# A change to a kernel

A Trainium2 kernel in Tile for eight cores. Each change is traced through the code before it is run; then its result is given, and at the end why.

## The inputs

From the reference program:

~~~python
kernel_name = 'mk_seq_preln_d1_jaxref_r8_c0f5d7'
_drawn_inputs = setup_float32
def setup_float32(seed: int=0):
    np.random.seed(seed)
    _w = jnp.asarray
    def _L0_attn_setup():
        import jax, jax.numpy as jnp
        import numpy as np
        EPS = 1e-08
        def log_g(x):
            return jnp.where(x >= 0, jnp.log(jax.nn.relu(x) + 0.5 + EPS), -jax.nn.softplus(-x) + EPS)
        key = jax.random.key(0)
        k_x, k_w = jax.random.split(key)
        B, S, D, H = (8, 512, 128, 128)
        x_t = jax.random.normal(k_x, (B, S, D), dtype=jnp.float32)
        std = np.sqrt(2.0 / (5.0 * (3 * H)))
        W = jax.random.normal(k_w, (3 * H, D), dtype=jnp.float32) * std
        return {'x_t': x_t, 'W': W}
    _L0_attn_in = _L0_attn_setup()
    def _L0_ffn_setup():
        import jax, jax.numpy as jnp
        import numpy as np
        B, S, D, E, F = (2, 256, 128, 8, 512)
        key = jax.random.key(0)
        k1, k2, k3, k4 = jax.random.split(key, 4)
        x = jax.random.normal(k1, (B, S, D), dtype=jnp.float32)
        gate_w = jax.random.normal(k2, (E, D), dtype=jnp.float32) * 0.02
        w1 = jax.random.normal(k3, (E, D, F), dtype=jnp.float32) * 0.02
        w2 = jax.random.normal(k4, (E, F, D), dtype=jnp.float32) * 0.02
        return {'x': x, 'gate_w': gate_w, 'w1': w1, 'w2': w2}
    _L0_ffn_in = _L0_ffn_setup()
    _d = {'L0_attn_x_t': _L0_attn_in['x_t'], 'L0_attn_W': _L0_attn_in['W'], 'L0_ffn_gate_w': _L0_ffn_in['gate_w'], 'L0_ffn_w1': _L0_ffn_in['w1'], 'L0_ffn_w2': _L0_ffn_in['w2']}
    _x0 = _d['L0_attn_x_t']
    _d['L0_attn_x_t'] = jax.random.normal(jax.random.fold_in(jax.random.key(0), 1), (16, 256, 128), dtype=_x0.dtype)
    del _x0
    return _d
def setup_float32(seed=0):
    import zlib
    import numpy as np
    out = dict(_drawn_inputs(seed))
    spreads = {}
    factors = {}
    for name, (base, spread) in spreads.items():
        noise = np.random.default_rng([zlib.crc32(name.encode()), seed]).standard_normal(out[name].shape)
        drawn = base * np.exp(spread * noise) if base else spread * noise
        out[name] = jnp.asarray(drawn.astype(out[name].dtype))
    for name, factor in factors.items():
        out[name] = (out[name] * factor).astype(out[name].dtype)
    return out
def setup_inputs():
    return {k: jnp.asarray(v).astype(jnp.bfloat16) for k, v in setup_float32(0).items()}
~~~

## The kernel

This version passes the check below.

~~~python
import concourse.bass as bass
from concourse import mybir
from concourse.libnrt import PhysicalAddress
from concourse.replica_groups import get_dma_mask_from_physical, logical_to_physical_core_id
AF = mybir.ActivationFunctionType
OP = mybir.AluOpType
AX = mybir.AxisListType
BF = mybir.dt.bfloat16
F16 = mybir.dt.float16
F32 = mybir.dt.float32
U32 = mybir.dt.uint32
I32 = mybir.dt.int32
ET = mybir.EngineType
B, S, D, E, F = 16, 256, 128, 8, 512
T = 4
C = 64
NS = E * C
NX = D + E + 1
LN_EPS = 1e-05
EPS = 1e-08
def mask_to_root(arm, r):
    base = arm.logical - arm.logical % 8
    node = arm.node_id_4
    return get_dma_mask_from_physical(logical_to_physical_core_id(base + r, node), logical_to_physical_core_id(base, node))
def input_shard_spec():
    return {"L0_attn_x_t": (("core_a", "core_b", "hbm"), None, None)}
def kernel(tc, ins, outs):
    nc = tc.nc
    out = outs[0]
    x_in = ins["L0_attn_x_t"]
    w_in = ins["L0_attn_W"]
    gw_in = ins["L0_ffn_gate_w"]
    w1_in = ins["L0_ffn_w1"]
    w2_in = ins["L0_ffn_w2"]
    with (
        tc.sbuf_pool(name="const", bufs=1) as cp,
        tc.sbuf_pool(name="work", bufs=4) as wp,
        tc.tile_pool(name="psa", bufs=3, space=bass.MemoryType.PSUM) as psa,
        tc.tile_pool(name="psb", bufs=2, space=bass.MemoryType.PSUM) as psb,
        tc.tile_pool(name="psr", bufs=1, space=bass.MemoryType.PSUM) as psr,
        tc.tile_pool(name="psx", bufs=2, space=bass.MemoryType.PSUM) as psx,
    ):
        x = cp.tile([128, 2, 2, D], BF, name="x")
        w = cp.tile([128, 3, D], BF, name="w")
        gw = cp.tile([E, D], BF, name="gw")
        xv = x_in[:, :, :].rearrange("b (p j) d -> b p j d", j=2)
        nc.sync.dma_start(out=x[:, 0], in_=xv[0])
        nc.scalar.dma_start(out=x[:, 1], in_=xv[1])
        nc.sync.dma_start(out=w[:], in_=w_in[:, :].rearrange("(c p) d -> p c d", p=128))
        nc.scalar.dma_start(out=gw[:], in_=gw_in[:, :])
        w1 = cp.tile([128, E, F], BF, name="w1")
        w2 = cp.tile([128, E, 4, D], BF, name="w2")
        for e in range(0, E, 4):
            nc.sync.dma_start(out=w1[:, e : e + 4], in_=w1_in[e : e + 4, :, :].rearrange("e d f -> d e f"))
            nc.sync.dma_start(out=w2[:, e : e + 4], in_=w2_in[e : e + 4, :, :].rearrange("e (p c) d -> p e c d", c=4))
        eps = cp.tile([128, 1], F32, name="eps")
        mhalf = cp.tile([128, 1], F32, name="mhalf")
        onesb = cp.tile([128, 128], BF, name="onesb")
        ident = cp.tile([128, 128], BF, name="ident")
        identh = cp.tile([128, 128], F16, name="identh")
        aug = cp.tile([128, 2, NX], F32, name="aug")
        tri = cp.tile([128, 128], BF, name="tri")
        iota8 = cp.tile([128, 2, E], F32, name="iota8")
        base = cp.tile([1, 2, E], BF, name="base")
        iotas = cp.tile([128, NS], F16, name="iotas")
        iotap = cp.tile([128, 4], F32, name="iotap")
        every = [cp.tile([128, 8, 2, D], BF, name=f"every{b}") for b in range(2)]
        nc.vector.memset(onesb[:], 1.0)
        nc.vector.memset(eps[:], LN_EPS)
        nc.vector.memset(mhalf[:], -0.5)
        for i in range(2):
            nc.vector.memset(aug[:, i, D + E : NX], (-1.0 if i == 0 else 1.0) / D)
        nc.gpsimd.affine_select(out=ident[:], in_=onesb[:], compare_op=OP.is_equal, fill=0.0, base=0,
                                pattern=[[-1, 128]], channel_multiplier=1)
        nc.gpsimd.affine_select(out=tri[:], in_=onesb[:], compare_op=OP.is_gt, fill=0.0, base=0,
                                pattern=[[1, 128]], channel_multiplier=-1)
        nc.gpsimd.iota(iota8[:], pattern=[[0, 2], [1, E]], base=0, channel_multiplier=0, allow_small_or_imprecise_dtypes=True)
        nc.gpsimd.iota(base[:], pattern=[[0, 2], [C, E]], base=0, channel_multiplier=0, allow_small_or_imprecise_dtypes=True)
        nc.gpsimd.iota(iotas[:], pattern=[[1, NS]], base=0, channel_multiplier=0, allow_small_or_imprecise_dtypes=True)
        nc.gpsimd.iota(iotap[:], pattern=[[2 * C, 4]], base=0, channel_multiplier=1, allow_small_or_imprecise_dtypes=True)
        for b in range(2):
            nc.gpsimd.memset(every[b][:].bitcast(F32), 0.0)
        nc.gpsimd.tensor_copy(aug[:, 0, 0:D], ident[:])
        nc.gpsimd.tensor_copy(identh[:], ident[:])
        wT = cp.tile([128, 3, 128], BF, name="wT")
        st = cp.tile([128, 4, 6], F32, name="st")
        mv = cp.tile([128, 4, 2], F32, name="mv")
        sd = cp.tile([128, 4], F32, name="sd")
        rs = cp.tile([128, 4], F32, name="rs")
        xn = cp.tile([128, 4, D], BF, name="xn")
        xnT = [cp.tile([128, S], BF, name=f"xnT{b}") for b in range(2)]
        sp = [cp.tile([128, 2, S], F32, name=f"sp{b}") for b in range(2)]
        dd = [cp.tile([128, S], F32, name=f"d{b}") for b in range(2)]
        gsum = cp.tile([E, 1], F32, name="gsum")
        gm = cp.tile([E, 1], F32, name="gm")
        gwc = cp.tile([E, D], F32, name="gwc")
        xr = cp.tile([128, 4, 128], F32, name="xr")
        fg = [cp.tile([128, S], F32, name=f"fg{b}") for b in range(2)]
        sh = [cp.tile([128, S], F32, name=f"sh{b}") for b in range(2)]
        gg = [cp.tile([128, S], F32, name=f"gg{b}") for b in range(2)]
        v = [cp.tile([128, S], F32, name=f"v{b}") for b in range(2)]
        hT = [cp.tile([128, S], F32, name=f"hT{b}") for b in range(2)]
        res = [cp.tile([128, 2, D], BF, name=f"res{b}") for b in range(2)]
        m8 = [cp.tile([128, 2, 8], F32, name=f"m8{b}") for b in range(2)]
        i8 = [cp.tile([128, 2, 8], U32, name=f"i8{b}") for b in range(2)]
        mask = [cp.tile([128, 2, E], BF, name=f"mask{b}") for b in range(2)]
        prod = [cp.tile([128, 2, E], F32, name=f"prod{b}") for b in range(2)]
        slot = [cp.tile([128, 2], F32, name=f"slot{b}") for b in range(2)]
        slot16 = [cp.tile([128, 2], F16, name=f"slot16{b}") for b in range(2)]
        nm = [cp.tile([128, 2], F32, name=f"nm{b}") for b in range(2)]
        st2 = [[cp.tile([128, 6], F32, name=f"st2{b}{j}") for j in range(2)] for b in range(2)]
        va = [[cp.tile([128, 2], F32, name=f"va{b}{j}") for j in range(2)] for b in range(2)]
        vs = [[cp.tile([128, 1], F32, name=f"vs{b}{j}") for j in range(2)] for b in range(2)]
        rs2 = [[cp.tile([128, 1], F32, name=f"rs2{b}{j}") for j in range(2)] for b in range(2)]
        xc = [cp.tile([128, 2, D], BF, name=f"xc{b}") for b in range(2)]
        P = [cp.tile([128, 2, NS], BF, name=f"P{b}") for b in range(2)]
        xs = [[cp.tile([128, NS // n], BF, name=f"xs{b}{i}") for i in range(n)] for b, n in ((0, 2), (1, 1))]
        srow = [cp.tile([128, S], F16, name=f"srow{b}") for b in range(2)]
        PT = [[cp.tile([128, S], BF, name=f"PT{b}{q}") for q in range(4)] for b in range(2)]
        warm = cp.tile([128, 1], F32, name="warm")
        def stats(b):
            for j in range(2):
                nc.vector.bn_stats(st[:, 2 * b + j], x[:, b, j])
        def spread(b):
            for j in range(2):
                nc.vector.bn_aggr(mv[:, 2 * b + j], st[:, 2 * b + j])
            bs = slice(2 * b, 2 * b + 2)
            nc.scalar.activation(sd[:, bs], mv[:, bs, 1], AF.Sqrt, bias=eps[:])
        def inverse(b):
            bs = slice(2 * b, 2 * b + 2)
            nc.vector.reciprocal(rs[:, bs], sd[:, bs])
        def normed(b, j, eng, pn):
            t = 2 * b + j
            eng.tensor_scalar(xn[:, t], x[:, b, j], mv[:, t, 0:1], rs[:, t : t + 1], op0=OP.subtract, op1=OP.mult)
            nc.tensor.transpose(pn[:, j], xn[:, t], ident[:])
        def gates(b, pn):
            nc.vector.tensor_copy(xnT[b][:].rearrange("d (p j) -> d j p", j=2), pn[:])
            g = psa.tile([128, 2, S], F32, tag="pa", name="gfi")
            for c in range(2):
                nc.tensor.matmul(g[:, c], lhsT=wT[:, c], rhs=xnT[b][:], start=True, stop=True)
            nc.scalar.activation(sp[b][:], g[:], AF.Softplus, scale=-1.0)
        def drive(b, gh):
            nc.vector.scalar_tensor_tensor(gg[b][:], gh[b][:], 0.5 + EPS, sh[b][:], op0=OP.add, op1=OP.max)
        def weigh(b, eng):
            eng.scalar_tensor_tensor(v[b][:], fg[b][:], 1.0, gg[b][:], op0=OP.subtract, op1=OP.mult)
        def scan(b):
            nc.vector.tensor_tensor_scan(hT[b][:], fg[b][:], v[b][:], 0.0, op0=OP.mult, op1=OP.add)
        def add_state(b):
            for j in range(2):
                hj = hT[b][:].rearrange("d (p j) -> d j p", j=2)[:, j]
                nc.tensor.matmul(x1[b][:, j], lhsT=hj, rhs=aug[:, 1], start=False, stop=j == 1)
        def peak(b):
            for j in range(2):
                nc.vector.max(m8[b][:, j], x1[b][:, j, D : D + E])
        def moments(b, j):
            nc.vector.bn_stats(st2[b][j][:], x1[b][:, j, 0:D])
        def choose(b):
            for j in range(2):
                nc.vector.max_index(i8[b][:, j], m8[b][:, j], x1[b][:, j, D : D + E])
        def variance(b, j):
            nc.vector.bn_aggr(va[b][j][:], st2[b][j][:])
        def rstd(b, j):
            nc.vector.tensor_scalar(vs[b][j][:], va[b][j][:, 1:2], LN_EPS, None, op0=OP.add)
            nc.gpsimd.tensor_tensor(rs2[b][j][:], vs[b][j][:], mhalf[:], op=OP.pow)
        def onehot(b):
            nc.vector.tensor_tensor(mask[b][:], iota8[:], i8[b][:, :, 0:1].to_broadcast([128, 2, E]), op=OP.is_equal)
        t = {}
        def rank(b):
            rk = t["rk", b] = psr.tile([128, 2, E], F32, tag="pr", name="rk")
            nc.tensor.matmul(rk[:], lhsT=onesb[0:1, :], rhs=base[:], start=True, stop=False)
            nc.tensor.matmul(rk[:, 0], lhsT=tri[:], rhs=mask[b][:, 0], start=False, stop=False)
            nc.tensor.matmul(rk[:, 1], lhsT=onesb[:], rhs=mask[b][:, 0], start=False, stop=False)
            nc.tensor.matmul(rk[:, 1], lhsT=tri[:], rhs=mask[b][:, 1], start=False, stop=True)
        def centre(b):
            nc.scalar.copy(nm[b][:], x1[b][:, :, D + E])
            for j in range(2):
                nc.scalar.activation(xc[b][:, j], x1[b][:, j, 0:D], AF.Identity, bias=nm[b][:, j : j + 1])
        def pick(b):
            nc.vector.tensor_tensor(prod[b][:], mask[b][:], t["rk", b][:], op=OP.mult)
        def place(b):
            nc.vector.tensor_reduce(slot[b][:], prod[b][:], axis=AX.X, op=OP.add)
        def place16(b):
            nc.vector.tensor_copy(slot16[b][:], slot[b][:])
        def spread_slots(b):
            psl = t["psl", b] = psr.tile([128, 2, 128], F32, tag="pr", name="psl")
            for j in range(2):
                nc.tensor.matmul(psl[:, j], lhsT=slot16[b][:, j : j + 1].to_broadcast([128, 128]), rhs=identh[:], start=True, stop=True)
        def slotrow(b):
            nc.scalar.copy(srow[b][:], t["psl", b][:].rearrange("p t q -> p (t q)"))
        def sortmat(b, j):
            nc.vector.tensor_scalar(P[b][:, j], iotas[:], slot[b][:, j : j + 1], rs2[b][j][:], op0=OP.is_equal, op1=OP.mult)
        def gather(b, j):
            k = len(xs[b])
            n = NS // k
            for i in range(k):
                if j == 0:
                    t["xs", b, i] = psa.tile([128, n], F32, tag="pa", name="pxs")
            for i in range(k):
                nc.tensor.matmul(t["xs", b, i][:], lhsT=xc[b][:, j], rhs=P[b][:, j, i * n : (i + 1) * n], start=j == 0, stop=j == 1)
        def sorted_rows(b, i, eng):
            if eng is nc.scalar:
                eng.copy(xs[b][i][:], t["xs", b, i][:])
            else:
                eng.tensor_copy(xs[b][i][:], t["xs", b, i][:])
        def unsortmat(b, q):
            nc.vector.tensor_scalar(PT[b][q][:], srow[b][:], iotap[:, q : q + 1], None, op0=OP.is_equal)
        def up(b, q):
            h = t["h", b, q] = psa.tile([128, 2, 4, C], F32, tag="pa", name="h")
            for k in range(2):
                e = 2 * q + k
                n = E // len(xs[b])
                for c in range(4):
                    nc.tensor.matmul(h[:, k, c], lhsT=w1[:, e, c::4], rhs=xs[b][e // n][:, (e % n) * C : (e % n + 1) * C],
                                     start=True, stop=True)
        def act(b, q):
            g = t["g", b, q] = wp.tile([128, 2, 4, C], BF, name="g")
            nc.scalar.activation(g[:], t["h", b, q][:], AF.Gelu)
        def down(b, q):
            o = t["o", b, q] = psb.tile([128, D], F32, tag="pb", name="o")
            for c in range(4):
                for k in range(2):
                    nc.tensor.matmul(o[k * C : (k + 1) * C], lhsT=t["g", b, q][:, k, c], rhs=w2[:, 2 * q + k, c], start=c == 0, stop=c == 3)
        def outb(b, q):
            ob = t["ob", b, q] = wp.tile([128, D], BF, name="ob")
            nc.vector.tensor_copy(ob[:], t["o", b, q][:])
        def back(b, q):
            for j in range(2):
                nc.tensor.matmul(x1[b][:, j, 0:D], lhsT=PT[b][q][:, j * 128 : (j + 1) * 128], rhs=t["ob", b, q][:],
                                 start=False, stop=q == 3 and j == 1, skip_group_check=True)
        def result(b, eng):
            if eng is nc.scalar:
                eng.copy(res[b][:], x1[b][:, :, 0:D])
            else:
                eng.tensor_copy(res[b][:], x1[b][:, :, 0:D])
        def busy(n, pool=psb, tag="pb"):
            pb = pool.tile([128, 512], F32, tag=tag, name="busy")
            for _ in range(n):
                nc.tensor.matmul(pb[:], lhsT=ident[:], rhs=x[:].rearrange("p b j d -> p (b j d)"), start=True, stop=True)
        with tc.manual_schedule(engines={ET.PE, ET.Activation, ET.DVE}):
            pxr = psx.tile([128, 4, 128], BF, tag="px", name="pxr")
            for b in range(2):
                for j in range(2):
                    nc.tensor.transpose(pxr[:, 2 * b + j], x[:, b, j], ident[:])
            pw = psr.tile([128, 3, 128], BF, tag="pr", name="pw")
            for c in range(3):
                nc.tensor.transpose(pw[:, c], w[:, c], ident[:])
            pn = [psb.tile([128, 2, 128], BF, tag="pb", name="pn") for b in range(2)]
            stats(0)
            spread(0)
            stats(1)
            nc.scalar.copy(xr[:], pxr[:])
            inverse(0)
            spread(1)
            nc.scalar.copy(wT[:], pw[:])
            normed(0, 0, nc.vector, pn[0])
            normed(0, 1, nc.vector, pn[0])
            inverse(1)
            normed(1, 0, nc.vector, pn[1])
            normed(1, 1, nc.vector, pn[1])
            gates(0, pn[0])
            gates(1, pn[1])
            nc.vector.tensor_reduce(gsum[:], gw[:], axis=AX.X, op=OP.add)
            nc.vector.tensor_scalar(gm[:], gsum[:], 1.0 / D, None, op0=OP.mult)
            nc.vector.tensor_scalar(gwc[:], gw[:], gm[:], None, op0=OP.subtract)
            gh = [psb.tile([128, S], F32, tag="pb", name="gh") for b in range(2)]
            for b in range(2):
                nc.tensor.matmul(gh[b][:], lhsT=wT[:, 2], rhs=xnT[b][:], start=True, stop=True)
            pg = psr.tile([128, E], F32, tag="pr", name="pg")
            nc.tensor.transpose(pg[:], gwc[:], aug[0:E, 0, 0:E])
            busy(1, psa, "pa")
            nc.vector.tensor_copy(aug[:, 0, D : D + E], pg[:])
            nc.vector.tensor_scalar(aug[:, 1, 0 : D + E], aug[:, 0, 0 : D + E], -1.0, None, op0=OP.mult)
            for b in range(2):
                nc.vector.tensor_tensor(dd[b][:], sp[b][:, 0], sp[b][:, 1], op=OP.subtract)
            x1 = []
            for b in range(2):
                xl = psx.tile([128, 2, NX], F32, tag="px", name="x1")
                for j in range(2):
                    nc.tensor.matmul(xl[:, j], lhsT=xr[:, 2 * b + j], rhs=aug[:, 0], start=j == 0, stop=False)
                x1.append(xl)
            for b in range(2):
                nc.scalar.activation(sh[b][:], gh[b][:], AF.Sigmoid)
            for b in range(2):
                nc.scalar.activation(fg[b][:], dd[b][:], AF.Sigmoid, scale=-1.0)
            nc.scalar.activation(warm[:], eps[:], AF.Gelu)
            drive(0, gh)
            drive(1, gh)
            weigh(0, nc.vector)
            weigh(1, nc.vector)
            scan(0)
            scan(1)
            busy(2, psa, "pa")
            add_state(0)
            add_state(1)
            plan = [
                (19.90, peak, 0), (20.06, moments, 0, 0), (20.26, choose, 0), (20.41, variance, 0, 0), (20.49, moments, 0, 1),
                (20.68, onehot, 0), (20.77, rstd, 0, 0), (20.84, variance, 0, 1), (20.91, peak, 1), (21.06, rstd, 0, 1),
                (21.13, moments, 1, 0), (21.33, choose, 1), (21.48, pick, 0), (21.56, onehot, 1), (21.70, place, 0),
                (21.78, moments, 1, 1), (21.98, sortmat, 0, 0), (22.30, sortmat, 0, 1), (22.63, place16, 0),
                (22.70, variance, 1, 0), (22.78, variance, 1, 1), (22.85, pick, 1), (22.94, rstd, 1, 0), (23.00, rstd, 1, 1),
                (23.08, place, 1), (23.28, place16, 1), (23.70, sortmat, 1, 0), (24.02, unsortmat, 0, 0), (24.20, sortmat, 1, 1),
                (24.53, unsortmat, 0, 1), (24.73, unsortmat, 0, 2), (24.92, unsortmat, 0, 3), (25.16, sorted_rows, 1, 0, nc.vector),
                (25.83, outb, 0, 0), (26.10, outb, 0, 1), (26.30, unsortmat, 1, 0), (26.50, unsortmat, 1, 1), (26.70, unsortmat, 1, 2),
                (26.90, unsortmat, 1, 3), (27.40, outb, 0, 2), (27.70, outb, 0, 3), (28.60, result, 0, nc.vector),
                (28.95, outb, 1, 0), (29.20, outb, 1, 1), (29.60, outb, 1, 2), (29.80, outb, 1, 3), (30.50, result, 1, nc.scalar),
                (20.80, centre, 0), (22.10, centre, 1), (23.10, sorted_rows, 0, 0, nc.scalar), (23.37, sorted_rows, 0, 1, nc.scalar),
                (23.64, slotrow, 0), (24.00, act, 0, 0), (24.48, act, 0, 1), (24.96, act, 0, 2), (25.45, act, 0, 3),
                (25.93, slotrow, 1), (26.47, act, 1, 0), (26.95, act, 1, 1), (28.07, act, 1, 2), (28.55, act, 1, 3),
                (19.95, busy, 1), (20.97, rank, 0), (21.30, busy, 2), (21.85, rank, 1), (22.40, gather, 0, 0), (22.78, gather, 0, 1),
                (23.04, spread_slots, 0), (23.17, busy, 1), (23.50, up, 0, 0), (23.77, up, 0, 1), (24.03, up, 0, 2), (24.30, spread_slots, 1),
                (24.43, gather, 1, 0), (24.70, gather, 1, 1), (25.00, up, 0, 3), (25.37, down, 0, 0), (25.63, down, 0, 1),
                (26.00, up, 1, 0), (26.30, back, 0, 0), (26.43, up, 1, 1), (26.70, back, 0, 1), (26.94, down, 0, 2), (27.20, down, 0, 3),
                (27.60, up, 1, 2), (27.87, up, 1, 3), (28.10, back, 0, 2), (28.25, back, 0, 3), (28.50, down, 1, 0), (28.75, down, 1, 1),
                (29.03, down, 1, 2), (29.30, down, 1, 3), (29.70, back, 1, 0), (29.80, back, 1, 1), (29.90, back, 1, 2), (30.10, back, 1, 3),
            ]
            for _, stage, *args in sorted(plan, key=lambda p: p[0]):
                stage(*args)
        with tc.collective(replica_groups=[list(range(8))], shared_outs=[every[0][:], every[1][:]], sems=2) as cc:
            sems = cc.sems
            for arm in tc.SwitchCoreId([ET.Pool], n=256):
                me = arm.logical % 8
                if me == 0:
                    total = 0
                    for r in range(1, 8):
                        total += bin(mask_to_root(arm, r)).count("1")
                    cc.wait_entry_barrier(synchronizes=[every[0][:], every[1][:]])
                    for b in range(2):
                        cc.wait_inc(sems[b], total, acquire=[every[b][:]])
                else:
                    root = PhysicalAddress.from_phys(logical_to_physical_core_id(arm.logical - me, arm.node_id_4), node_id=arm.node_id_4)
                    for b in range(2):
                        cc.remote_dma(every[b][:, me], res[b][:], remote_sem=sems[b], pid=root.pnc, routing_id=root.rid,
                                      dma_engine_mask=mask_to_root(arm, me))
        ov = out[:, :, :].rearrange("(r b) (p j) d -> b p r j d", r=8, j=2)
        for b in range(2):
            eng = nc.sync if b == 0 else nc.scalar
            eng.dma_start(out=ov[b][:, 0], in_=res[b][:])
            eng.dma_start(out=ov[b][:, 1:4], in_=every[b][:, 1:4])
            eng.dma_start(out=ov[b][:, 4:8], in_=every[b][:, 4:8])
~~~

## The check

Each version is built for the chip and then run in the instruction-level simulator with its race detector on. The run must end, and the outputs must be finite and agree with the reference within bounds. A version can fail by a data race, a semaphore race, a deadlock, NaN or inf, wrong values, a read of memory that it has not written, or a refusal by the build. The simulator fills memory that was never written with NaN and refuses most reads of bytes that still belong to an earlier tile. Tile gives a tile its slot at its first write; tiles of one tag take their slots in the order in which the code first writes them, while other ready work may be reordered; a deadlock over slots is found when the kernel is built.

## Change 1, to the kernel above

~~~diff
--- before.py
+++ after.py
@@ -117,6 +117,7 @@
         xs = [[cp.tile([128, NS // n], BF, name=f"xs{b}{i}") for i in range(n)] for b, n in ((0, 2), (1, 1))]
         srow = [cp.tile([128, S], F16, name=f"srow{b}") for b in range(2)]
         PT = [[cp.tile([128, S], BF, name=f"PT{b}{q}") for q in range(4)] for b in range(2)]
+        most = cp.tile([1, 1], I32, name="most")
         warm = cp.tile([128, 1], F32, name="warm")
         def stats(b):
             for j in range(2):
@@ -166,17 +167,21 @@
             nc.vector.tensor_tensor(mask[b][:], iota8[:], i8[b][:, :, 0:1].to_broadcast([128, 2, E]), op=OP.is_equal)
         t = {}
         def rank(b):
-            rk = t["rk", b] = psr.tile([128, 2, E], F32, tag="pr", name="rk")
-            nc.tensor.matmul(rk[:], lhsT=onesb[0:1, :], rhs=base[:], start=True, stop=False)
+            rk = t["rk", b] = psr.tile([128, 4, E], F32, tag="pr", name="rk")
+            nc.tensor.matmul(rk[:, 0:2], lhsT=onesb[0:1, :], rhs=base[:], start=True, stop=False)
             nc.tensor.matmul(rk[:, 0], lhsT=tri[:], rhs=mask[b][:, 0], start=False, stop=False)
             nc.tensor.matmul(rk[:, 1], lhsT=onesb[:], rhs=mask[b][:, 0], start=False, stop=False)
-            nc.tensor.matmul(rk[:, 1], lhsT=tri[:], rhs=mask[b][:, 1], start=False, stop=True)
+            nc.tensor.matmul(rk[:, 1], lhsT=tri[:], rhs=mask[b][:, 1], start=False, stop=b == 0)
+            if b == 1:
+                for i in range(2):
+                    for j in range(2):
+                        nc.tensor.matmul(rk[:, 2 + i], lhsT=onesb[:], rhs=mask[i][:, j], start=False, stop=i + j == 2)
         def centre(b):
             nc.scalar.copy(nm[b][:], x1[b][:, :, D + E])
             for j in range(2):
                 nc.scalar.activation(xc[b][:, j], x1[b][:, j, 0:D], AF.Identity, bias=nm[b][:, j : j + 1])
         def pick(b):
-            nc.vector.tensor_tensor(prod[b][:], mask[b][:], t["rk", b][:], op=OP.mult)
+            nc.vector.tensor_tensor(prod[b][:], mask[b][:], t["rk", b][:, 0:2], op=OP.mult)
         def place(b):
             nc.vector.tensor_reduce(slot[b][:], prod[b][:], axis=AX.X, op=OP.add)
         def place16(b):
@@ -232,6 +237,39 @@
                 eng.copy(res[b][:], x1[b][:, :, 0:D])
             else:
                 eng.tensor_copy(res[b][:], x1[b][:, :, 0:D])
+        def largest():
+            nc.vector.tensor_reduce(most[:], t["rk", 1][0:1, 2:4].rearrange("p b e -> p (b e)"), axis=AX.X, op=OP.max)
+        def every_expert():
+            xa = cp.tile([128, 4, D], BF, name="xa")
+            xaT = cp.tile([128, 4, 128], BF, name="xaT")
+            mf = cp.tile([128, 4, E], F32, name="mf")
+            acc = cp.tile([128, 4, D], F32, name="acc")
+            for b in range(2):
+                for j in range(2):
+                    u = 2 * b + j
+                    nc.tensor.matmul(x1[b][:, j], lhsT=xr[:, u], rhs=aug[:, 0], start=j == 0, stop=False)
+                add_state(b)
+                nc.vector.tensor_copy(acc[:, 2 * b : 2 * b + 2], x1[b][:, :, 0:D])
+                nc.vector.tensor_copy(mf[:, 2 * b : 2 * b + 2], mask[b][:])
+                for j in range(2):
+                    u = 2 * b + j
+                    nc.vector.tensor_scalar(xa[:, u], xc[b][:, j], rs2[b][j][:], None, op0=OP.mult)
+                    pa = psb.tile([128, 128], BF, tag="pb", name="pa")
+                    nc.tensor.transpose(pa[:], xa[:, u], ident[:])
+                    nc.vector.tensor_copy(xaT[:, u], pa[:])
+            for e in range(E):
+                ga = wp.tile([128, 4, 4, 128], BF, name="ga")
+                for c in range(4):
+                    ha = psa.tile([128, 4, 128], F32, tag="pa", name="ha")
+                    nc.tensor.matmul(ha[:], lhsT=w1[:, e, c::4], rhs=xaT[:], start=True, stop=True)
+                    nc.scalar.activation(ga[:, c], ha[:], AF.Gelu)
+                for u in range(4):
+                    oa = psb.tile([128, D], F32, tag="pb", name="oa")
+                    for c in range(4):
+                        nc.tensor.matmul(oa[:], lhsT=ga[:, c, u], rhs=w2[:, e, c], start=c == 0, stop=c == 3)
+                    nc.vector.scalar_tensor_tensor(acc[:, u], oa[:], mf[:, u, e : e + 1], acc[:, u], op0=OP.mult, op1=OP.add)
+            for b in range(2):
+                nc.vector.tensor_copy(x1[b][:, :, 0:D], acc[:, 2 * b : 2 * b + 2])
         def busy(n, pool=psb, tag="pb"):
             pb = pool.tile([128, 512], F32, tag=tag, name="busy")
             for _ in range(n):
@@ -301,8 +339,8 @@
                 (23.08, place, 1), (23.28, place16, 1), (23.70, sortmat, 1, 0), (24.02, unsortmat, 0, 0), (24.20, sortmat, 1, 1),
                 (24.53, unsortmat, 0, 1), (24.73, unsortmat, 0, 2), (24.92, unsortmat, 0, 3), (25.16, sorted_rows, 1, 0, nc.vector),
                 (25.83, outb, 0, 0), (26.10, outb, 0, 1), (26.30, unsortmat, 1, 0), (26.50, unsortmat, 1, 1), (26.70, unsortmat, 1, 2),
-                (26.90, unsortmat, 1, 3), (27.40, outb, 0, 2), (27.70, outb, 0, 3), (28.60, result, 0, nc.vector),
-                (28.95, outb, 1, 0), (29.20, outb, 1, 1), (29.60, outb, 1, 2), (29.80, outb, 1, 3), (30.50, result, 1, nc.scalar),
+                (26.90, unsortmat, 1, 3), (27.40, outb, 0, 2), (27.70, outb, 0, 3), (23.32, largest),
+                (28.95, outb, 1, 0), (29.20, outb, 1, 1), (29.60, outb, 1, 2), (29.80, outb, 1, 3),
                 (20.80, centre, 0), (22.10, centre, 1), (23.10, sorted_rows, 0, 0, nc.scalar), (23.37, sorted_rows, 0, 1, nc.scalar),
                 (23.64, slotrow, 0), (24.00, act, 0, 0), (24.48, act, 0, 1), (24.96, act, 0, 2), (25.45, act, 0, 3),
                 (25.93, slotrow, 1), (26.47, act, 1, 0), (26.95, act, 1, 1), (28.07, act, 1, 2), (28.55, act, 1, 3),
@@ -315,6 +353,11 @@
             ]
             for _, stage, *args in sorted(plan, key=lambda p: p[0]):
                 stage(*args)
+            n = nc.values_load(most[0:1, 0:1], engines=[ET.PE, ET.Activation, ET.DVE], min_val=0, max_val=S)
+            with tc.If(n > 0, preferred_fallthrough_block=False):
+                every_expert()
+            result(0, nc.vector)
+            result(1, nc.scalar)
         with tc.collective(replica_groups=[list(range(8))], shared_outs=[every[0][:], every[1][:]], sems=2) as cc:
             sems = cc.sems
             for arm in tc.SwitchCoreId([ET.Pool], n=256):
~~~

### Trace

**Step 1. Hunks.**
- `most`: new [1, 1] I32 SBUF tile.
- `rank`: `rk` grows to [128, 4, E] (128 bytes, one bank, pool `psr`, tag `pr`, bufs 1). For b == 1, four further matmuls go into columns 2:4. `pick` reads 0:2.
- `largest` is new: DVE reads `rk` of b = 1 and writes `most`.
- `every_expert` is new: tiles `xa`, `xaT`, `mf`, `acc`, `ga`; PSUM `pa`, `oa` (tag `pb`), `ha` (tag `pa`); it rewrites `x1`.
- Plan: both `result` entries leave and `largest` enters at 23.32.
- Tail: `values_load`, `tc.If(n > 0)`, then both results.

**Step 2. The extra matmuls in `rank(1)`.** Do columns 2:4 accumulate on stale bytes? `rk[:, 0:2]` with `start=True` clears the written bits of the whole bank on all four quadrants, as the Trainium skill's PSUM page states. For i = 0, j = 0 the write to `rk[:, 2]` finds clear bits and overwrites; j = 1 adds. For i = 1 the same happens in `rk[:, 3]`. `stop=i + j == 2` is true only at i = 1, j = 1, and `stop=b == 0` keeps the group open until then. `mask[0]` (20.68) and `mask[1]` (21.56) are both written before 21.85. For b = 0 columns 2:4 stay unwritten, and `pick(0)` reads only 0:2. Every row of the result holds the counts, because `onesb` sums over all partitions.

**Step 3. Slot of `pr` against `largest`.** In the plan, the order of first writes is `rk` 0 (20.97), `rk` 1 (21.85), `psl` 0 (23.04), `psl` 1 (24.30), all in one slot. `rk` 1 used to have its last reader at 22.85; now it is `largest` at 23.32, later in code than the first write of `psl` 0. Is this a cycle? PE stops at `spread_slots(0)` until DVE finishes `largest`. DVE work in between:
- `rstd` 1 0 and 1 1 need `va`.
- `place` 1 needs `prod[1]`.
- `place16` 1 needs `slot[1]`.

Earlier DVE work, back to `sortmat` 0 1, needs `rs2` from Pool and `slot[0]`. `variance` 1 needs `st2`, from `x1`. None needs `psl` 0, `busy` at 23.17 or `up`. ACT before `slotrow(0)` has `sorted_rows` 0 0 and 0 1, fed by the gathers at 22.40 and 22.78, ahead of `spread_slots` on PE. `largest` itself needs only `rank(1)`. So DVE reaches `largest` independently, the slot frees, and PE goes on. There is a delay but no cycle, provided the order kept is per engine; a builder that demanded one global code order is not shown by the printed lines.

**Step 4. `largest` operands.** The input is PSUM fp32 [1, 16], from adjacent columns, partition 0. The output is SBUF int32. One PSUM tensor input on DVE is legal; integers up to 256 are exact in fp32. A max is no accumulation that loses precision. `most` is written here before `values_load` reads it.

**Step 5. The branch.** 256 rows over 8 experts force a maximum of at least 32, so `n > 0` always holds, and n ≤ 256 = `max_val`. `every_expert` therefore always runs, replacing the sorted result. Its engines are PE, ACT and DVE, exactly those in `engines=[...]`; no Pool instruction or DMA is issued inside.

**Step 6. Rebuilding `x1`.** After `back(1, 3)` the banks hold residual plus sorted FFN. The first new matmul has `start=j == 0`: it clears the bank and overwrites j = 0; j = 1 finds clear bits in columns 137..273 and overwrites. `add_state(b)` then adds hT·`aug[:, 1]` to both, with stop at j = 1. `xr`, `aug` and `hT` have no later writers. Is the old FFN sum left anywhere? No: every one of the 274 columns is rewritten. `acc` takes columns 0:D, the pure residual.

**Step 7. Tokens.** `mf` gets `mask[b]`: [128, 2, 8] BF to F32. `xa[:, u]` is `xc[b][:, j]` times `rs2[b][j]`, a [128, 1] F32 scalar; that is the normalised row, since `xc` was centred from the residual before any `back`. `pa` is BF, as is `xa`; the transpose output is 128 contiguous elements, so pairs fill whole words. u = 2 reuses the slot of u = 0 after its copy; u = 3 that of u = 1. At u = 0 the slots come from `o` tiles whose `outb` stages are earlier on DVE.

**Step 8. Expert loop.** e = 0, c = 0: `ha` is 4·128·4 = 2048 bytes, one bank; `rhs=xaT[:]` has 512 columns. c = 3 needs the slot of c = 0, freed by ACT's Gelu, which depends on nothing later on PE. `w1[:, e, c::4]` selects f = 4p + c, and `w2` is laid out by `(p c)`, so f matches. `oa` for u = 0 sums c = 0..3 with start only at c = 0. u = 2 waits for the DVE read of u = 0, which is queued ahead. e = 4 reuses `ga` of e = 0 after its four u groups. e = 7 ends the same way. The update takes `oa` from PSUM, `acc` from SBUF and scalar `mf[:, u, e : e + 1]`; output over `acc` is element for element. Only the chosen expert has mask 1, so acc = residual + its FFN, the unweighted sum that `PT` also gave.

**Step 9. Write back.** DVE writes `x1[b][:, :, 0:D]` in fp32, a 4-byte dtype, so PSUM accepts it. No matmul follows on that bank, so written bits do not matter. `result(0)` and `result(1)` read these bytes and are traced after the branch; Tile orders tile accesses across engines. The removed plan entries had no dependants but the remote DMA and stores, which still follow `res`.

**Step 10. Space.** Growth is about 4 KiB for `xa`, `xaT`, `mf` and `acc`, plus 16 KiB for four `ga`; `w1`, `w2` and `every` are 8 KiB each and the rest is small, far below 208 KiB. PSUM stays at 3 + 2 + 1 + 2 = 8 banks.

**Step 11. Weighing.** No fault is established. The riskiest new access is `largest` reading `rk` behind the first write of `psl` 0; it closes because the `place16, 1` and earlier DVE lines need nothing from `psl`. The next risk is the builder's handling of tiles first written inside the branch, about which the Trainium skill does not say. The always-taken branch computes the full answer by itself. The forecast is a pass.

Verdict before the run: it passes the check (chance of passing: 80 in 100).

### Result

The version passed the check.

## Why change 1 passed

A near version deadlocked:

~~~text
concourse.bass_interp.DeadlockException: Deadlock detected!
Tile pc_423 (needed by I-424, InstMatmult from kernel.py::240) is waiting for a slot of tag 'pr' of pool 'psr' (bufs=1); all of that tag's slots are held by psl_415.
If the tiles on a line above must be live at the same time, raise bufs= for their tag or give some of them another tag.
Core 0, ins I-425, InstMatmult from kernel.py::240 deadlocked waiting for instruction I-424, InstMatmult from kernel.py::240 to start in instruction I-425
Core 0, ins I-426, InstMatmult from kernel.py::240 deadlocked waiting for instruction I-425, InstMatmult from kernel.py::240 to start in instruction I-426
[cut]
~~~

From that version to this one (the hunks that bear on the fault; one other is left out):

~~~diff
--- before.py
+++ after.py
@@ -168,9 +168,13 @@
         t = {}
         def rank(b):
-            rk = t["rk", b] = psr.tile([128, 2, E], F32, tag="pr", name="rk")
-            nc.tensor.matmul(rk[:], lhsT=onesb[0:1, :], rhs=base[:], start=True, stop=False)
+            rk = t["rk", b] = psr.tile([128, 4, E], F32, tag="pr", name="rk")
+            nc.tensor.matmul(rk[:, 0:2], lhsT=onesb[0:1, :], rhs=base[:], start=True, stop=False)
             nc.tensor.matmul(rk[:, 0], lhsT=tri[:], rhs=mask[b][:, 0], start=False, stop=False)
             nc.tensor.matmul(rk[:, 1], lhsT=onesb[:], rhs=mask[b][:, 0], start=False, stop=False)
-            nc.tensor.matmul(rk[:, 1], lhsT=tri[:], rhs=mask[b][:, 1], start=False, stop=True)
+            nc.tensor.matmul(rk[:, 1], lhsT=tri[:], rhs=mask[b][:, 1], start=False, stop=b == 0)
+            if b == 1:
+                for i in range(2):
+                    for j in range(2):
+                        nc.tensor.matmul(rk[:, 2 + i], lhsT=onesb[:], rhs=mask[i][:, j], start=False, stop=i + j == 2)
         def centre(b):
             nc.scalar.copy(nm[b][:], x1[b][:, :, D + E])
@@ -234,11 +238,6 @@
             else:
                 eng.tensor_copy(res[b][:], x1[b][:, :, 0:D])
-        def census():
-            pc = t["pc"] = psr.tile([1, 2, E], F32, tag="pr", name="pc")
-            for b in range(2):
-                for j in range(2):
-                    nc.tensor.matmul(pc[:, b], lhsT=onesb[:, 0:1], rhs=mask[b][:, j], start=b + j == 0, stop=b + j == 2)
         def largest():
-            nc.vector.tensor_reduce(most[:], t["pc"][:].rearrange("p b e -> p (b e)"), axis=AX.X, op=OP.max)
+            nc.vector.tensor_reduce(most[:], t["rk", 1][0:1, 2:4].rearrange("p b e -> p (b e)"), axis=AX.X, op=OP.max)
         def every_expert():
             xa = cp.tile([128, 4, D], BF, name="xa")
@@ -341,5 +340,5 @@
                 (24.53, unsortmat, 0, 1), (24.73, unsortmat, 0, 2), (24.92, unsortmat, 0, 3), (25.16, sorted_rows, 1, 0, nc.vector),
                 (25.83, outb, 0, 0), (26.10, outb, 0, 1), (26.30, unsortmat, 1, 0), (26.50, unsortmat, 1, 1), (26.70, unsortmat, 1, 2),
-                (26.90, unsortmat, 1, 3), (27.40, outb, 0, 2), (27.70, outb, 0, 3), (25.75, largest),
+                (26.90, unsortmat, 1, 3), (27.40, outb, 0, 2), (27.70, outb, 0, 3), (23.32, largest),
                 (28.95, outb, 1, 0), (29.20, outb, 1, 1), (29.60, outb, 1, 2), (29.80, outb, 1, 3),
                 (20.80, centre, 0), (22.10, centre, 1), (23.10, sorted_rows, 0, 0, nc.scalar), (23.37, sorted_rows, 0, 1, nc.scalar),
@@ -347,5 +346,5 @@
                 (25.93, slotrow, 1), (26.47, act, 1, 0), (26.95, act, 1, 1), (28.07, act, 1, 2), (28.55, act, 1, 3),
                 (19.95, busy, 1), (20.97, rank, 0), (21.30, busy, 2), (21.85, rank, 1), (22.40, gather, 0, 0), (22.78, gather, 0, 1),
-                (23.04, spread_slots, 0), (23.17, busy, 1), (23.50, up, 0, 0), (23.77, up, 0, 1), (24.03, up, 0, 2), (24.30, spread_slots, 1), (24.55, census),
+                (23.04, spread_slots, 0), (23.17, busy, 1), (23.50, up, 0, 0), (23.77, up, 0, 1), (24.03, up, 0, 2), (24.30, spread_slots, 1),
                 (24.43, gather, 1, 0), (24.70, gather, 1, 1), (25.00, up, 0, 3), (25.37, down, 0, 0), (25.63, down, 0, 1),
                 (26.00, up, 1, 0), (26.30, back, 0, 0), (26.43, up, 1, 1), (26.70, back, 0, 1), (26.94, down, 0, 2), (27.20, down, 0, 3),
~~~

The place most easily broken is the single slot of tag `pr` in pool `psr` (`bufs=1`). Tile hands it on in the order of first writes and, as the message shows, a new tile waits until the holder is done.

The near version added a fifth user in the plan, `pc`, at `(24.55, census)` on PE, after `(24.30, spread_slots, 1)` with only `(24.43, gather, 1, 0)` between them. The message has the new tile waiting while `psl_415` holds the slot; by the order of first writes that is `psl` of b = 1, the last tile of the tag before `pc`. Its reader `slotrow, 1` stands at 25.93 on ACT, behind `act, 0, 3` at 25.45, which needs `up, 0, 3` at 25.00, queued on PE behind `census`. That closes the cycle.

Here the counts go into spare columns of a tile that already holds the slot: `rk[:, 2 + i]` of `rank(1)`. No new tile asks for it. The price is one more reader, `largest`, before `psl` of b = 0 may start. `(23.32, largest)` keeps that safe: the DVE stages ahead of it, through `place16, 1`, need nothing from `psl`.

Left at 25.75, it would stand behind `unsortmat, 0, 0`, which reads `srow[0]` and so needs `psl` of b = 0: another cycle by the code (not run).

The accumulation holds too: by the PSUM page, `start=True` on `rk[:, 0:2]` clears the bits of the whole bank, so columns 2:4 are first overwritten, then added to.

On a chip. No chip run of this version is shown, and a pass in the simulator leaves that open.

The trace in hindsight. Step 3 decided it: it followed DVE, PE and ACT up to `largest` and found nothing there that needs `psl`. Step 3 left open whether order is kept per engine or as one global code order, and step 11 left open how tiles first written inside the branch are handled. Both rested on builder behaviour not printed; the pass settles them for this version in the build and simulator only. The trace did not ask what a later place for `largest` would do, which is where the margin is thin.

To carry over. When a reader or a tile is added to a tag with one slot, trace each engine's queue from the holder's last reader back, and check that nothing ahead of that reader depends on work queued behind the next tile's first write. Putting the new data in spare columns of the tile already there avoids another slot request, provided its new reader stands early enough.
